# A change to a kernel

A Trainium2 kernel in raw Bass. Each change is traced through the code before it is run; then its result is given, and at the end why.

## The kernel

This version passes the check below. Parts that the changes do not touch are left out, as marked.

~~~python
from contextlib import ExitStack
import concourse.bass as bass
from concourse import mybir
F32 = mybir.dt.float32
BF16 = mybir.dt.bfloat16
I32 = mybir.dt.int32
ALU = mybir.AluOpType
ACT = mybir.ActivationFunctionType
AX_X = mybir.AxisListType.X
P = 128
EPS = 1e-5
TINY = 1e-20
TILES = 4
GROUP = TILES * P
U = 4
KEEP = 3
WIN = 64
BEYOND = 64
WIDE = 256
EARLY = 3
def gnn_kernel(nc, E, x, xt, src, dst, dst_rows, ea, W1, b1, g1, be1, W2, b2, g2, be2, Wl, bl, out):
    N, F = x.shape
    NG, FE = ea.shape[0], ea.shape[1] // 2
    H2 = W2.shape[1] // P
    NT = 25
    PN = N // NT
    NI = NG // U
    assert F == P and FE * 2 == P and NT * PN == N and NG == NI * U and H2 == 2
    assert (NG - 1) * GROUP < E <= NG * GROUP
    YROWS = 25 * P
    NB = (N + WIDE) // WIDE
    NAGG = NB * WIDE
    assert NAGG >= N + WIN and NI % 2 == 0
    CH = 4 * PN
    CHUNKS = [(c, min(CH, N - c)) for c in range(0, N, CH)]
    NC = len(CHUNKS)
    DVE_MEAN = 2
    DVE_RELU = 4
    BATCH = [(t, min(4, NT - t)) for t in range(0, NT, 4)]
    XLOADS = [BATCH[0:1], BATCH[1:2], BATCH[2:4], BATCH[4:]]
    YSAVES = [BATCH[0:2], BATCH[2:4], BATCH[4:6], BATCH[6:]]
    ytab = nc.dram_tensor("ytab", (YROWS, F), F32, kind="Internal").ap()
    h2x_dram = nc.dram_tensor("h2x_dram", (P, H2, N), F32, kind="Internal").ap()
    spill = nc.dram_tensor("spill", (NI, P, TILES * F), F32, kind="Internal").ap()
    rc_dram = nc.dram_tensor("rc_dram", (N,), F32, kind="Internal").ap()
    hot_dram = nc.dram_tensor("hot_dram", (NI, P, U * TILES * WIN), BF16, kind="Internal").ap()
    ctx = ExitStack()
    with ctx:
        def sb(name, shape, dt=F32):
            return ctx.enter_context(nc.sbuf_tensor(name, shape, dt))
        def pb(name, shape):
            return ctx.enter_context(nc.psum_tensor(name, shape, F32))
        def sem(name):
            return ctx.enter_context(nc.semaphore(name))
        GF = TILES * F
        res = sb("res", [P, NI * KEEP * GF])
        work = sb("work", [P, 6, GF])
        away = work[:, 0, :]
# ... lines 59 to 64 left out
        eat = work2
# ... lines 66 to 68 left out
        agg = sb("agg", [P, NAGG])
# ... lines 70 to 75 left out
        w1e = sb("w1e", [P, 2, F])
        iota = sb("iota", [P, WIN])
# ... lines 78 to 80 left out
        col = sb("col", [P, 24])
# ... lines 82 to 84 left out
        RCN = NI // 2 - 5
        XTP = NT // RCN
        RCP = 5
        RCW = N // RCP
        CUTS = [(0, PN // 16 * 16), (PN // 16 * 16, PN)]
        NODEIN = 16 * ((H2 + len(CUTS)) * (RCN + 1) + 3 + 3 * H2)
        TAB = 16 * (len(CUTS) * len(YSAVES) + 1)
# ... lines 92 to 95 left out
        at = NI * KEEP * GF
        def tail(n):
            nonlocal at
            at -= n
            return res[:, at:at + n]
        xt0 = tail(N)
        ysb = tail(NT * F)
        dsti = tail(TILES * NG)
        drow = tail(GROUP)
        drowb = tail(P)
# ... lines 106 to 111 left out
        def head(n):
            nonlocal near
            near += n
            return res[:, near - n:near]
# ... lines 116 to 133 left out
        XP = 10
        XW = XP * NT
        XN = PN // XP
        XLAST = (PN - XN * XP) * NT
        w2x = agg[:, 0:H2 * P]
        h2x = agg[:, 3 * GF:3 * GF + H2 * XW]
        xgt = [agg[:, (1 + k) * GF:(2 + k) * GF] for k in range(2)]
        assert H2 * XW <= 512 and XLAST and XN + 1 <= (NI * KEEP * GF - N) // (KEEP * GF) - 1
        psT = [pb(f"psT{i}", [P, 512]) for i in range(2)]
        psH = [pb(f"psH{i}", [P, GF]) for i in range(2)]
        psC = [pb(f"psC{i}", [P, GF]) for i in range(2)]
        psS = pb("psS", [P, 512])
        psX = pb("psX", [P, 512])
        psA = [psH[0], psH[1], psC[0], psC[1]]
        psP = [psH[0], psH[1], psT[0], psC[1]]
        negu = psX[:, 0:F].unsqueeze(1).broadcast_to([P, TILES, F])
        COLS = [(k, min(512, NAGG - k)) for k in range(0, NAGG, 512)]
        psK = [psT[1], psC[0], psH[0], psH[1]]
        assert NG <= P and WIN * U <= 512
        BANK = [psT[0], psT[1], psS] + psA
        s_x = [sem(f"x_loaded{k}") for k in range(len(XLOADS))]
# ... lines 155 to 157 left out
        s_src = sem("src_loaded")
# ... lines 159 to 163 left out
        s_rowf = sem("rows_as_float")
        s_rowt = sem("rows_turned")
        s_idx = sem("indices_ready")
        s_yps = sem("y_psum")
        s_ysb = sem("y_ready")
        s_zr = sem("zeros_ready")
        s_tab = sem("table_written")
# ... lines 171 to 174 left out
        prod_ready = sem("ea_product_ready")
        gathered = [sem(f"gathered{i}") for i in range(U)]
# ... lines 177 to 179 left out
        h_ready = sem("h_ready")
        sq_ready = sem("sq_ready")
        h_summed = sem("h_summed")
        sq_summed = sem("sq_summed")
        s_folded = sem("sums_folded")
        spilled = sem("spilled")
# ... lines 186 to 190 left out
        cnt_summed = sem("cnt_columns_summed")
# ... lines 192 to 241 left out
        s_out = sem("out_written")
        C_SUM, C_G, C_BE, C_B1, C_M, C_Q, C_V, C_SD, C_R, C_S, C_T, C_U, C_AG = range(13)
        k2 = col[:, 14:20]
        def c(i, n=1):
            return col[:, i:i + n]
        def resg(i, q):
            return res[:, bass.ds((i * KEEP + q) * GF, GF)]
        def slot(i, q):
            return resg(i, q) if q < KEEP else away
        def sq_fold(k):
            return sq[:, 0, k * F:(k + 1) * F]
        def tiles(g):
            return g.rearrange("p (j f) -> p j f", j=TILES)
        def first(i, q, back_by):
            return isinstance(i, int) and U * i + q < back_by
        def normalise(act, b, zv, zov):
            t0, n = BATCH[b]
            act.wait_ge(s_ln, b + 1)
            for t in range(t0, t0 + n):
                act.activation(zov[:, t, :], zv[:, t, :], ACT.Identity, bias=nm3[0:PN, t:t + 1],
                               scale=rs3[0:PN, t:t + 1]).then_inc(s_zo, 1)
        def counts_out(q):
            q.dma_start(cntc[0:PN, :], cnt[0:1, 0:N]).then_inc(s_cc, 16)
        def counts_to_dram(q):
            q.wait_ge(s_rc, 2)
            q.dma_start(rc_dram.rearrange("(p t) -> p t", t=NT), cntc[0:PN, :]).then_inc(s_rcd, 16)
        def counts_back(q, k):
            if k == 0:
                q.wait_ge(s_rcd, 16)
                q.wait_ge(agg_set, 2)
            cut = slice(k * RCW, (k + 1) * RCW)
            q.dma_start(cnt[:, cut], rc_dram[cut].partition_broadcast(P)).then_inc(s_rcb, 16)
        def invert_counts(dve):
            dve.wait_ge(s_cc, 16)
            dve.tensor_scalar(cntc[0:PN, :], cntc[0:PN, :], 1.0, None, ALU.max).then_inc(s_rc, 1)
            dve.wait_ge(s_rc, 1)
            dve.reciprocal(cntc[0:PN, :], cntc[0:PN, :]).then_inc(s_rc, 1)
# ... lines 279 to 324 left out
        def _(sp):
# ... lines 326 to 337 left out
            def load_ea(i, q):
                if not first(i, q, U):
                    sp.wait_ge(prod_ready, U * i + q - U + 1)
                sp.dma_start(eat[:, q, :], ea[bass.ds(i * U + q, 1), :, :].rearrange("g p e -> (g p) e")
                             ).then_inc(ea_loaded[q], 16)
# ... lines 343 to 347 left out
            for part in YSAVES:
                t, n = part[0][0], sum(w for _, w in part)
                done += len(part)
                sp.wait_ge(s_ysb, done)
                for a, b in CUTS:
                    sp.dma_start(yv[a:b, t:t + n, :], ysv[a:b, t:t + n, :]).then_inc(s_tab, 16)
            for k, v in enumerate((g2, be2, b2)):
                for h in range(H2):
                    sp.dma_start(k2[:, 2 * k + h:2 * k + h + 1],
                                 v[h * P:(h + 1) * P].rearrange("(p a) -> p a", a=1)).then_inc(s_nodein, 16)
            def place_counts(i):
                bases = [sp.value_load(basei[0:1, U * i + q:U * i + q + 1], min_val=0, max_val=N) for q in range(U)]
                sp.wait_ge(cnt_copied, i + 1)
                for q in range(U):
                    g = U * i + q
                    sp.dma_start(cnt[g:g + 1, bass.ds(bases[q], WIN)], cnts[:, q * WIN:(q + 1) * WIN]
                                 ).then_inc(cnt_placed, 16)
            sp.wait_ge(s_idx, 1)
            for i in range(1, NI):
                for q in range(U):
                    load_ea(i, q)
                place_counts(i - 1)
            place_counts(NI - 1)
            sp.wait_ge(spilled, 16 * NI)
            sp.wait_ge(hot_saved, 16 * NI)
            sp.wait_ge(s_folded, 3)
            wide = sp.value_load(rowi[0:1, 0:1], min_val=0, max_val=N)
            def load_hot(i, par):
                sp.dma_start((hotb, hotb2)[par][:, :, :].rearrange("p q w -> p (q w)"),
                             hot_dram[bass.ds(i, 1), :, :].rearrange("a p w -> (a p) w")
                             ).then_inc(hot_back[par], 16)
            def load_back(i):
                sp.wait_ge(m_ready, U * i + 1)
                sp.sem_inc(slot_passed, 1)
                sp.wait_ge(reload, 16 * (i + 1))
                sp.sem_inc(slot_passed, 1)
                sp.dma_start(resg(i, 0), spill[bass.ds(i + 1, 1), :, :].rearrange("a p f -> (a p) f")
                             ).then_inc(reload, 16)
            h2v = h2.rearrange("p (h t c) -> p h t c", h=H2, t=NT)
            xnv2 = xn[0:PN, :].rearrange("p (t f) -> p t f", t=NT)
            def load_nodes(k, half):
                for h in range(H2 if half == 0 else 0):
                    sp.dma_start(h2v[:, h, bass.ds(k * XTP, XTP), :],
                                 h2x_dram[:, h, bass.ds(k * XTP * PN, XTP * PN)].rearrange("p (t c) -> p t c", c=PN)
                                 ).then_inc(s_nodein, 16)
                if half == 1:
                    for a, b in CUTS:
                        sp.dma_start(xnv2[a:b, bass.ds(k * XTP, XTP), :],
                                     x[bass.ds(k * XTP * PN, XTP * PN), :].rearrange("(t p) f -> p t f", p=PN)[a:b]
                                     ).then_inc(s_nodein, 16)
            def load_rest():
                for h in range(H2):
                    sp.dma_start(h2v[:, h, RCN * XTP:NT, :],
                                 h2x_dram[:, h, RCN * XTP * PN:N].rearrange("p (t c) -> p t c", c=PN)
                                 ).then_inc(s_nodein, 16)
                for a, b in CUTS:
                    sp.dma_start(xnv2[a:b, RCN * XTP:NT, :],
                                 x[RCN * XTP * PN:N, :].rearrange("(t p) f -> p t f", p=PN)[a:b]).then_inc(s_nodein, 16)
            def load_weights():
                sp.dma_start(w2, W2[F:2 * F, :]).then_inc(s_nodein, 16)
                sp.dma_start(wl.rearrange("p (k c) -> p k c", k=H2), Wl.rearrange("(k p) c -> p k c", k=H2)
                             ).then_inc(s_nodein, 16)
                sp.dma_start(blr[0:PN, :], bl.partition_broadcast(PN)).then_inc(s_nodein, 16)
# ... lines 411 to 417 left out
                def load_step(i, par):
                    sp.wait_ge(hotf_ready, U * (i - 1))
                    sp.sem_inc(slot_passed, 1)
                    load_hot(i, par)
                    load_back(i - 1)
# ... lines 423 to 455 left out
            for b, (t, n) in enumerate(BATCH):
                sp.wait_ge(s_zo, t + n)
                for c0, c1 in CUTS:
                    sp.dma_start(ov[c0:c1, t:t + n, :], zov[c0:c1, t:t + n, :]).then_inc(s_out, 16)
            sp.wait_ge(s_out, 16 * len(CUTS) * len(BATCH))
        @block.gpsimd
        def _(pool):
            pool.memset(ident[:, :], 0.0).then_inc(s_pool, 1)
            pool.wait_ge(s_pool, 1)
            pool.affine_select(out=ident[:, :], in_=ident[:, :], compare_op=ALU.not_equal, fill=1.0, base=0,
                               pattern=[[-1, P]], channel_multiplier=1).then_inc(s_ident, 1)
            pool.memset(zeros, 0.0).then_inc(s_zr, 1)
            pool.iota(iota[:, :], [[1, WIN]], base=0, channel_multiplier=0,
                      allow_small_or_imprecise_dtypes=True)
            pool.memset(onesb[:, :], 1.0)
            pool.memset(onesf, 1.0).then_inc(s_onesf, 1)
            pool.memset(ones[:, :], 1.0)
            pool.memset(epsc[:, :], EPS)
            pool.drain().then_inc(s_set, 1)
            def gather_x(q):
                rows = slot(0, q)
                for j in range(TILES):
                    pool.indirect_dma_start(
                        rows[:, j * F:(j + 1) * F], None, x,
                        bass.IndirectOffsetOnAxis(ap=srci[:, j, q:q + 1], axis=0)
                    ).then_inc(x_gathered[q], 16)
            def gather(i, q):
                g = U * i + q
                if i >= 2:
                    pool.wait_ge(h_ready, g - U + 1)
                if q == KEEP and i:
                    pool.wait_ge(spilled, 16 * i)
                    pool.wait_ge(sq_ready, g - U + 1)
                    pool.wait_ge(h_summed, g - U + 1)
                if (i + 1) * KEEP * GF > NI * KEEP * GF - N and q == 0:
                    pool.wait_ge(x_ps, XN + 1)
                rows = res[:, (i * KEEP + q) * GF:(i * KEEP + q + 1) * GF] if q < KEEP else away
                for j in range(TILES):
                    pool.indirect_dma_start(
                        rows[:, j * F:(j + 1) * F], None, ytab,
                        bass.IndirectOffsetOnAxis(ap=srci[:, j, g:g + 1], axis=0)
                    ).then_inc(gathered[q], 16)
            pool.wait_ge(s_src, 16)
            for q in range(EARLY):
                if q == EARLY - 1:
                    pool.wait_ge(s_yps, len(BATCH))
                gather_x(q)
            pool.wait_ge(s_tab, TAB)
            pool.wait_ge(s_idx, 1)
            for i in range(NI):
                for q in range(EARLY if i == 0 else 0, U):
                    gather(i, q)
            def add_window(i, q):
                g = U * i + q
                base = nc.values_load(basei[0:1, bass.ds(g, 1)], engines=(mybir.EngineType.Pool,), min_val=0,
                                      max_val=N, skip_runtime_bounds_check_because="dst holds node numbers")
                pool.wait_ge(wsum_ready, g + 1)
                if not first(i, q, 1):
                    pool.wait_ge(agg_added, g)
                w = agg[:, bass.ds(base, WIN)]
                pool.tensor_tensor(w, w, wsum[:, q, :], ALU.add).then_inc(agg_added, 1)
# ... lines 517 to 534 left out
        def _(pe):
            pe.wait_ge(s_ident, 1)
            def spread_bases():
                pe.wait_ge(s_rowf, 2)
                pe.matmul(psT[0][:, 0:NG], drowb[0:NG, :], ident[0:NG, 0:NG], start=True, stop=True)
                pe.transpose(psT[1][0:1, 0:NG], rowst[0:NG, 2:3], ident[0:NG, 0:NG]).then_inc(s_rowt, 1)
            xtv = xt0.rearrange("f (t p) -> f t p", t=NT)
            LISTS = len(BATCH) - 1
            for b, (t0, n) in enumerate(BATCH):
                pe.wait_ge(s_x[next(k for k, part in enumerate(XLOADS) if BATCH[b] in part)], 16)
                if b == 0:
                    pe.wait_ge(s_wsgn, 1)
                if b == LISTS:
                    spread_bases()
                if b >= 2:
                    pe.wait_ge(s_ysb, b - 1)
                for t in range(n):
                    last = pe.matmul(psH[b % 2][0:PN, t * F:(t + 1) * F], xtv[:, t0 + t, :], w1x[:, :],
                                     start=True, stop=True)
                last.then_inc(s_yps, 1)
            pe.wait_ge(s_idx, 1)
            pe.wait_ge(s_set, 1)
            pe.wait_ge(s_wsgn, 2)
            def product(i, q):
                g = U * i + q
                pe.wait_ge(ea_loaded[q], 16 * (i + 1))
                if not first(i, q, U):
                    pe.wait_ge(h_ready, g - U + 1)
                for b in range(2):
                    last = pe.matmul(psP[q][:, b * 2 * F:(b + 1) * 2 * F], eat[:, q, b * P:(b + 1) * P],
                                     w1e[:, :, :].rearrange("p a f -> p (a f)"), start=True, stop=True)
                last.then_inc(prod_ready, 1)
            def turn_first(q):
                if q < EARLY:
                    pe.wait_ge(x_gathered[q], 64)
                    if q >= 2:
                        pe.wait_ge(xg_copied, q - 1)
                    for j in range(TILES):
                        last = pe.transpose(psC[q % 2][:, j * P:(j + 1) * P], slot(0, q)[:, j * F:(j + 1) * F],
                                            ident[:, :])
                    last.then_inc(xg_turned, 1)
            def product_first(q):
                pe.wait_ge(ea_loaded[q], 16)
                if q == 0:
                    pe.wait_ge(s_ysb, len(BATCH))
                if q == 2:
                    pe.wait_ge(s_idx, 1)
                for b in range(2):
                    last = pe.matmul(psP[q][:, b * 2 * F:(b + 1) * 2 * F], eat[:, q, b * P:(b + 1) * P],
                                     w1e[:, :, :].rearrange("p a f -> p (a f)"), start=(b == 0), stop=(q >= EARLY and b == 1))
                if q < EARLY:
                    pe.wait_ge(xg_copied, q + 1)
                    for j in range(TILES):
                        last = pe.matmul(psP[q][:, j * F:(j + 1) * F], xgt[q % 2][:, j * P:(j + 1) * P], w1x[:, :],
                                         start=False, stop=(j == TILES - 1))
                last.then_inc(prod_ready, 1)
            def counts(i):
                pe.wait_ge(hotb_ready, U * (i + 1))
                if not (isinstance(i, int) and i == 0):
                    pe.wait_ge(cnt_copied, i)
                for j in range(TILES):
                    last = pe.matmul(psC[0][:, 0:U * WIN].rearrange("p (q w) -> p q w", q=U), onesb[:, :],
                                     hotb[:, :, j * WIN:(j + 1) * WIN], start=(j == 0), stop=(j == TILES - 1))
                last.then_inc(cnt_ps, 1)
            def x_product(k, n):
                if not (isinstance(k, int) and k == 0):
                    pe.wait_ge(x_out, H2 * k)
                for h in range(H2):
                    last = pe.matmul(psT[1][:, h * XW:h * XW + n * NT].rearrange("o (p t) -> o p t", t=NT), w2x[:, h * P:(h + 1) * P],
                                     xtv[:, :, bass.ds(k * XP, n)].rearrange("f t p -> f p t"), start=True, stop=True)
                last.then_inc(x_ps, 1)
            def edge_step(i):
                for q in range(U):
                    product(i, q)
                counts(i)
            turn_first(0)
            for q in range(U):
                if q < U - 1:
                    turn_first(q + 1)
                product_first(q)
            counts(0)
            x_product(0, XP)
            edge_step(1)
            with pe.Fori(2, XN + 1) as i:
                x_product(i - 1, XP)
                edge_step(i)
            x_product(XN, PN - XN * XP)
            with pe.Fori(XN + 1, NI) as i:
                edge_step(i)
            pe.wait_ge(cnt_placed, 16 * NG)
            pe.wait_ge(s_onesf, 1)
            pe.wait_ge(x_out, H2 * (XN + 1))
            pe.wait_ge(h_ready, NG - 2)
            for n, (c0, cw) in enumerate(COLS):
                if n >= len(psK):
                    pe.wait_ge(cnt_whole, n - len(psK) + 1)
                pe.matmul(psK[n % len(psK)][:, 0:cw], onesf[0:NG, :], cnt[0:NG, c0:c0 + cw], start=True, stop=True
                          ).then_inc(cnt_summed, 1)
            for k in range(2):
                pe.wait_ge(s_folded, k + 1)
                last = pe.matmul(psT[0][:, k:k + 1], sq_fold(k), ones[:, :], start=True, stop=True)
            last.then_inc(s_folded, 1)
            pe.wait_ge(s_uin, 1)
            pe.matmul(psX[:, 0:F], onesf, work[:, 3, 0:F], start=True, stop=True).then_inc(s_ups, 1)
            wide = pe.value_load(rowi[0:1, 0:1], min_val=0, max_val=N)
            def window_sum(i, q):
                g = U * i + q
                pe.wait_ge(m_ready, g + 1)
                pe.wait_ge(hotf_ready, g + 1)
                if not first(i, q, 4):
                    pe.wait_ge(wsum_ready, g - 3)
                for j in range(TILES):
                    n = min(WIN + BEYOND, (TILES - j) * WIN)
                    last = pe.matmul(psA[q][:, 0:n], mx[:, q, j * F:(j + 1) * F], hotf[:, q, j * WIN:j * WIN + n],
                                     start=(j == 0), stop=(j == TILES - 1))
                last.then_inc(summed, 1)
# ... lines 651 to 688 left out
            def bias(b):
                for t in range(BATCH[b][1]):
                    pe.matmul(BANK[b][0:PN, t * F:(t + 1) * F], ident[0:PN, 0:PN], blr[0:PN, :], start=(t == 0),
                              stop=False)
# ... lines 693 to 697 left out
            for b, (t0, n) in enumerate(BATCH):
                pe.wait_ge(s_h2r, b + 1 if b < DVE_RELU else H2 * (b + 1) - DVE_RELU)
                pe.wait_ge(s_h2rd, min(b + 1, DVE_RELU))
                for t in range(n):
                    o = BANK[b][0:PN, t * F:(t + 1) * F]
                    for h in range(H2):
                        n0 = h * N + (t0 + t) * PN
                        last = pe.matmul(o, h2r[:, n0:n0 + PN], wl[:, h * F:(h + 1) * F], start=False,
                                         stop=(t == n - 1 and h == H2 - 1))
                last.then_inc(s_ops, 1)
                if 1 <= b < len(BATCH) - 3:
                    bias(b + 3)
        @block.scalar
        def _(act):
            act.dma_start(gbc, g1.partition_broadcast(P)).then_inc(s_w1x, 16)
            act.dma_start(srci[:, :, :], src).then_inc(s_src, 16)
            act.dma_start(w1x[:, :], W1[0:F, :]).then_inc(s_w1x, 16)
            act.dma_start(drow[0:NG, :].bitcast(I32), dst_rows).then_inc(s_rows, 16)
            act.dma_start(dsti.bitcast(I32).rearrange("p (j g) -> p j g", j=TILES), dst).then_inc(s_rows, 16)
            for b, (t, n) in enumerate(BATCH):
                act.wait_ge(s_yps, b + 1)
                act.activation(ysb[0:PN, t * F:(t + n) * F], psH[b % 2][0:PN, 0:n * F], ACT.Copy).then_inc(s_ysb, 1)
            def x_rows_out(q):
                act.wait_ge(xg_turned, q + 1)
                if q >= 2:
                    act.wait_ge(prod_ready, q - 1)
                act.activation(xgt[q % 2], psC[q % 2][:, :], ACT.Copy).then_inc(xg_copied, 1)
            def squares(i, q):
                g = U * i + q
                act.wait_ge(h_ready, g + 1)
                if q == KEEP:
                    act.dma_start(spill[bass.ds(i, 1), :, :].rearrange("a p f -> (a p) f"), away).then_inc(spilled, 16)
                elif q == KEEP - 1:
                    act.wait_ge(hotb_ready, U * i + U)
                    act.dma_start(hot_dram[bass.ds(i, 1), :, :].rearrange("a p w -> (a p) w"),
                                  hotb[:, :, :].rearrange("p q w -> p (q w)")).then_inc(hot_saved, 16)
                if not first(i, q, 2):
                    act.wait_ge(sq_summed, g - 1)
                act.activation(sq[:, q % 2, :], slot(i, q), ACT.Square).then_inc(sq_ready, 1)
            def x_product_out(k, n):
                act.wait_ge(x_ps, k + 1)
                if not (isinstance(k, int) and k == 0):
                    act.wait_ge(x_saved, 16 * k)
                for h in range(H2):
                    act.activation(h2x[:, h * XW:h * XW + n * NT], psT[1][:, h * XW:h * XW + n * NT], ACT.Copy).then_inc(x_out, 1)
                act.wait_ge(x_out, H2 * (k + 1))
                act.dma_start(h2x_dram[:, :, bass.ds(k * XW, n * NT)],
                              h2x.rearrange("p (h c) -> p h c", h=H2)[:, :, 0:n * NT]).then_inc(x_saved, 16)
            def counts_out_row(i):
                act.wait_ge(cnt_ps, i + 1)
                if not (isinstance(i, int) and i == 0):
                    act.wait_ge(cnt_placed, 16 * U * i)
                act.activation(cnts, psC[0][0:1, 0:U * WIN], ACT.Copy).then_inc(cnt_copied, 1)
            def whole_counts(n):
                c0, cw = COLS[n]
                act.wait_ge(cnt_summed, n + 1)
                act.activation(cnt[:, c0:c0 + cw], psK[n % len(psK)][:, 0:cw], ACT.Copy).then_inc(cnt_whole, 1)
            def edge_step(i, k=None, n=XP):
                for q in range(U):
                    if isinstance(i, int) and i == 0 and q + 1 < EARLY:
                        x_rows_out(q + 1)
                    squares(i, q)
                    if q == 0 and not (isinstance(i, int) and i == 0):
                        counts_out_row(i - 1)
                    if isinstance(i, int) and i == NI - 1 and q == 1:
                        counts_out_row(i)
                    if isinstance(i, int) and i == NI - 1 and q == 2:
                        for m in range(len(COLS)):
                            whole_counts(m)
                    if q == 0 and k is not None:
                        x_product_out(k, n)
            x_rows_out(0)
            edge_step(0)
            act.wait_ge(s_tab, TAB)
            edge_step(1, 0)
            with act.Fori(2, XN + 1) as i:
                edge_step(i, i - 1)
            edge_step(XN + 1, XN, PN - XN * XP)
            with act.Fori(XN + 2, NI - 1) as i:
                edge_step(i)
            edge_step(NI - 1)
            def mark_edgeless(half):
                if half == 0:
                    act.wait_ge(cnt_whole, len(COLS))
                    act.wait_ge(x_saved, 16 * (XN + 1))
                cut = slice(half * NAGG // 2, (half + 1) * NAGG // 2)
                act.activation(agg[:, cut], cnt[:, cut], ACT.Relu, bias=ones[:, :], scale=-1.0).then_inc(agg_set, 1)
            mark_edgeless(0)
            act.wait_ge(s_bn1, 4)
# ... lines 787 to 789 left out
            def hot_rows(i, q, par, uses):
                g = U * i + q
                if q == 0:
                    act.wait_ge(hot_back[par], 16 * uses)
                if not first(i, q, 4):
                    act.wait_ge(summed, g - 3)
                act.activation(hotf[:, q, :], (hotb, hotb2)[par][:, q, :], ACT.Copy).then_inc(hotf_ready, 1)
            def window_out(i, q):
                g = U * i + q
                act.wait_ge(summed, g + 1)
                if not first(i, q, 4):
                    act.wait_ge(agg_added, g - 3)
                act.activation(wsum[:, q, :], psA[q][:, 0:WIN], ACT.Copy).then_inc(wsum_ready, 1)
            def spread_step(i, par, uses):
                for q in range(U):
                    hot_rows(i, q, par, uses)
                    if q >= 2:
                        window_out(i, q - 2)
                    elif not (isinstance(i, int) and i == 0):
                        window_out(i - 1, q + 2)
# ... lines 810 to 833 left out
            def relu(n):
                c0, cw = CHUNKS[n]
                for h in range(H2 if n >= DVE_RELU else 1):
                    act.activation(h2r[:, h * N + c0:h * N + c0 + cw], h2[:, h * N + c0:h * N + c0 + cw], ACT.Relu,
                                   bias=colh[:, 12 + h:13 + h], scale=colh[:, 10 + h:11 + h]).then_inc(s_h2r, 1)
# ... lines 839 to 848 left out
        def _(dve):
            chain = [0]
            def link(ins):
                chain[0] += 1
                ins.then_inc(s_dv, 1)
                dve.wait_ge(s_dv, chain[0])
# ... lines 855 to 885 left out
            link(dve.tensor_copy(basei[0:1, :], psT[0][0:1, 0:NG]))
            dve.memset(col[:, C_M:C_M + 1], 0.0).then_inc(s_idx, 1)
            def onehot_b(i, q):
                g = U * i + q
                if q == 0 and not (isinstance(i, int) and i == 0):
                    dve.wait_ge(cnt_ps, i)
                    dve.wait_ge(hot_saved, 16 * i)
                dve.tensor_tensor(hotb[:, q, :].rearrange("p (j w) -> p j w", j=TILES),
                                  iota[:, :].unsqueeze(1).broadcast_to([P, TILES, WIN]),
                                  loc[:, :, bass.ds(g, 1)].broadcast_to([P, TILES, WIN]), ALU.is_equal).then_inc(hotb_ready, 1)
            def make_h(i, q):
                g = U * i + q
                dve.wait_ge(prod_ready, g + 1)
                if isinstance(i, int) and i == 0 and q < EARLY:
                    dve.tensor_copy(slot(i, q), psP[q][:, :]).then_inc(h_ready, 1)
                    return
                dve.wait_ge(gathered[q], 64 * i if q < EARLY else 64 * (i + 1))
                dve.tensor_tensor(slot(i, q), psP[q][:, :], slot(i, q), ALU.add).then_inc(h_ready, 1)
            def sum_h(i, q):
                g = U * i + q
                dve.wait_ge(h_ready, g + 1)
                if not first(i, q, 1):
                    dve.wait_ge(h_summed, g)
                dve.tensor_tensor(psS[:, :], slot(i, q), psS[:, :], ALU.add).then_inc(h_summed, 1)
            def sum_sq(i, q):
                g = U * i + q
                dve.wait_ge(sq_ready, g + 1)
                if not first(i, q, 1):
                    dve.wait_ge(sq_summed, g)
                dve.tensor_tensor(psX[:, :], sq[:, q % 2, :], psX[:, :], ALU.add).then_inc(sq_summed, 1)
            def fold(k, ps):
                dve.tensor_reduce(sq_fold(k), ps[:, :].rearrange("p (j f) -> p f j", j=TILES), AX_X, ALU.add
                                  ).then_inc(s_folded, 1)
            def edge_step(i):
                for q in range(U):
                    make_h(i, q)
                    if isinstance(i, int) and i == NI - 1:
                        for k in range(1, U if q == 0 else 0):
                            onehot_b(i, k)
                    elif q < U - 1:
                        onehot_b(i, q + 1)
                    else:
                        onehot_b(i + 1, 0)
                    sum_h(i, q)
                    if isinstance(i, int) and U * i + q == NG - 1:
                        dve.wait_ge(h_summed, NG)
                        dve.wait_ge(sq_summed, NG - 1)
                        fold(0, psS)
                    sum_sq(i, q)
            dve.wait_ge(s_set, 1)
            dve.wait_ge(s_idx, 1)
            onehot_b(0, 0)
            edge_step(0)
            with dve.Fori(1, NI - 1) as i:
                edge_step(i)
            edge_step(NI - 1)
            dve.wait_ge(sq_summed, NG)
            fold(1, psX)
            def bn(ins):
                bnc[0] += 1
                ins.then_inc(s_bn1, 1)
                dve.wait_ge(s_bn1, bnc[0])
# ... lines 948 to 963 left out
            def maxes(i, q):
                g = U * i + q
                if not first(i, q, 4):
                    dve.wait_ge(summed, g - 3)
                if q < KEEP:
                    hin = resg(i, q)
                else:
                    dve.wait_ge(reload, 16 * (i + 1))
                    hin = back if isinstance(i, int) and i == 0 else resg(i - 1, 0)
                dve.tensor_tensor(tiles(mx[:, q, :]), tiles(hin), negu, ALU.max).then_inc(m_ready, 1)
            def sum_step(i):
                for q in range(U):
                    maxes(i, q)
# ... lines 977 to 1012 left out
            def b2n(ins):
                bn2[0] += 1
                ins.then_inc(s_bn2, 1)
                dve.wait_ge(s_bn2, bn2[0])
# ... lines 1017 to 1045 left out
            def out_relu(b):
                t0, n = BATCH[b]
                dve.wait_ge(s_ops, b + 1)
                dve.scalar_tensor_tensor(out=z[0:PN, t0 * F:(t0 + n) * F], in0=BANK[b][0:PN, 0:n * F], scalar=0.0,
                                         in1=xn[0:PN, t0 * F:(t0 + n) * F], op0=ALU.max, op1=ALU.add).then_inc(s_z, 1)
            def row_stats(b):
                t0, n = BATCH[b]
                dve.wait_ge(s_z, b + 1)
                for t in range(t0, t0 + n):
                    ins = dve.bn_stats(b3[:, t, :], zv[:, t, :])
                ins.then_inc(s_rst, 1)
            def join_stats(b):
                t0, n = BATCH[b]
                dve.wait_ge(s_rst, b + 1)
                for t in range(t0, t0 + n):
                    ins = dve.bn_aggr(m3[:, t, :], b3[:, t, :])
                ins.then_inc(s_rag, 1)
            def rstd(b):
                t0, n = BATCH[b]
                dve.wait_ge(s_sqrt3, b + 1)
                dve.reciprocal(rs3[0:PN, t0:t0 + n], rs3[0:PN, t0:t0 + n]).then_inc(s_rs, 1)
            def shift(b):
                t0, n = BATCH[b]
                dve.wait_ge(s_rs, b + 1)
                dve.scalar_tensor_tensor(out=nm3[0:PN, t0:t0 + n], in0=m3[:, t0:t0 + n, 0], scalar=-1.0,
                                         in1=rs3[0:PN, t0:t0 + n], op0=ALU.mult, op1=ALU.mult).then_inc(s_ln, 1)
            NBT = len(BATCH)
# ... lines 1073 to 1079 left out
_INS = ['x', 'src', 'dst', 'edge_attr_64', 'L0_gnn_W1', 'L0_gnn_b1', 'L0_gnn_g1', 'L0_gnn_be1', 'L0_gnn_W2',
        'L0_gnn_b2', 'L0_gnn_g2', 'L0_gnn_be2', 'L0_gnn_Wl', 'L0_gnn_bl']
def kernel(**inputs):
# ... lines 1083 to 1088 left out
    x, src, dst, ea = (given[name] for name in _INS[:4])
    N, F = x.shape
    E, FE = ea.shape
    NT = 25
    NG = -(-E // GROUP)
    def whole_groups(a, fill):
        return np.concatenate([a, np.full((NG * GROUP - E,) + a.shape[1:], fill, a.dtype)])
    src, dst, ea = whole_groups(src, N), whole_groups(dst, N), whole_groups(ea, 0)
    laid = {
        'x': x,
        'x_turned': x.reshape(N // NT, NT, F).transpose(2, 1, 0),
        'src': src.reshape(NG, P, TILES).transpose(1, 2, 0),
        'dst': dst.reshape(NG, P, TILES).transpose(1, 2, 0),
        'dst_rows': dst.reshape(NG, GROUP),
        'edge_attr': ea.reshape(NG, P, 2, 2, FE).transpose(0, 3, 4, 2, 1).reshape(NG, 2 * FE, 2 * P),
    }
    laid.update((name, given[name]) for name in _INS[4:])
    for name, a in laid.items():
        a = np.ascontiguousarray(a)
        arrays[f"in_{name}"] = a
        args.append(nc.dram_tensor(f"in_{name}", a.shape, mybir.dt.from_np(a.dtype), kind="ExternalInput").ap())
    shape = inputs['x'].shape
    args.append(nc.dram_tensor("out_dram", shape, F32, kind="ExternalOutput").ap())
# ... lines 1112 to 1115 left out
~~~

## The check

Each version is built for the chip and then run in the instruction-level simulator with its race detector on. The run must end, and the outputs must be finite and agree with the reference within bounds. A version can fail by a data race, a semaphore race, a deadlock, NaN or inf, wrong values, a read of memory that it has not written, or a refusal by the build. The simulator fills memory that was never written with NaN and refuses most reads of bytes that still belong to an earlier tile.

## Change 1, to the kernel above

~~~diff
--- before.py
+++ after.py
@@ -17,8 +17,12 @@
 WIN = 64
 BEYOND = 64
 WIDE = 256
+PE_FROM, PE_TO = 1, 19
+PE_TILES = 2
+PORTIONS = [(0, 7), (7, 14), (14, 20), (20, 25)]
+T3 = 20
 EARLY = 3
-def gnn_kernel(nc, E, x, xt, src, dst, dst_rows, ea, W1, b1, g1, be1, W2, b2, g2, be2, Wl, bl, out):
+def gnn_kernel(nc, E, x, xt, src, src_rows, dst, dst_rows, ea, W1, b1, g1, be1, W2, b2, g2, be2, Wl, bl, out):
     N, F = x.shape
     NG, FE = ea.shape[0], ea.shape[1] // 2
     H2 = W2.shape[1] // P
@@ -99,6 +103,11 @@
             at -= n
             return res[:, at:at + n]
         xt0 = tail(N)
+        ypart = tail(3 * NT * F // 2).bitcast(BF16).rearrange("p (k t f) -> p k t f", k=3, t=NT)
+        srcb = tail(PE_TILES * P).bitcast(I32)
+        srcd = tail(PE_TILES * P // 2).bitcast(BF16)
+        hot3 = tail((NT - T3) * PE_TILES * P // 2).bitcast(BF16).rearrange("p (t e) -> p t e", t=NT - T3)
+        assert at >= (PE_TO + 1) * KEEP * GF
         ysb = tail(NT * F)
         dsti = tail(TILES * NG)
         drow = tail(GROUP)
@@ -136,7 +145,11 @@
         XN = PN // XP
         XLAST = (PN - XN * XP) * NT
         w2x = agg[:, 0:H2 * P]
-        h2x = agg[:, 3 * GF:3 * GF + H2 * XW]
+        h2x = agg[:, H2 * P:H2 * P + H2 * XW]
+        hot012 = agg[:, NAGG - T3 * PE_TILES * P // 2:NAGG].bitcast(BF16).rearrange("p (t e) -> p t e", t=T3)
+        assert H2 * P + H2 * XW <= NAGG - T3 * PE_TILES * P // 2 and PORTIONS[-1] == (T3, NT) and len(PORTIONS) == U
+        def node_hot(t):
+            return hot012[0:PN, t, :] if t < T3 else hot3[0:PN, t - T3, :]
         xgt = [agg[:, (1 + k) * GF:(2 + k) * GF] for k in range(2)]
         assert H2 * XW <= 512 and XLAST and XN + 1 <= (NI * KEEP * GF - N) // (KEEP * GF) - 1
         psT = [pb(f"psT{i}", [P, 512]) for i in range(2)]
@@ -145,10 +158,11 @@
         psS = pb("psS", [P, 512])
         psX = pb("psX", [P, 512])
         psA = [psH[0], psH[1], psC[0], psC[1]]
-        psP = [psH[0], psH[1], psT[0], psC[1]]
+        psP = [psH[0], psH[1], psH[0], psH[1]]
+        psG = psT[0][:, 0:PE_TILES * F]
         negu = psX[:, 0:F].unsqueeze(1).broadcast_to([P, TILES, F])
         COLS = [(k, min(512, NAGG - k)) for k in range(0, NAGG, 512)]
-        psK = [psT[1], psC[0], psH[0], psH[1]]
+        psK = [psT[1], psC[0], psC[1]]
         assert NG <= P and WIN * U <= 512
         BANK = [psT[0], psT[1], psS] + psA
         s_x = [sem(f"x_loaded{k}") for k in range(len(XLOADS))]
@@ -164,6 +178,13 @@
         s_rowf = sem("rows_as_float")
         s_rowt = sem("rows_turned")
         s_idx = sem("indices_ready")
+        s_yhi = sem("y_high_part")
+        s_ylow = sem("y_low_parts")
+        src_loaded = sem("src_spread_loaded")
+        src_down = sem("src_less_partition")
+        nodes_hot = sem("node_onehots_ready")
+        nodes_used = sem("node_onehots_used")
+        rows_out = sem("taken_rows_copied")
         s_yps = sem("y_psum")
         s_ysb = sem("y_ready")
         s_zr = sem("zeros_ready")
@@ -242,6 +263,7 @@
         s_out = sem("out_written")
         C_SUM, C_G, C_BE, C_B1, C_M, C_Q, C_V, C_SD, C_R, C_S, C_T, C_U, C_AG = range(13)
         k2 = col[:, 14:20]
+        down = col[:, 20:21]
         def c(i, n=1):
             return col[:, i:i + n]
         def resg(i, q):
@@ -252,6 +274,12 @@
             return sq[:, 0, k * F:(k + 1) * F]
         def tiles(g):
             return g.rearrange("p (j f) -> p j f", j=TILES)
+        def gathers_in(i, taken):
+            if taken:
+                return 16 * (TILES - PE_TILES) * (i + 1) + 16 * PE_TILES * PE_FROM
+            if isinstance(i, int) and i < PE_FROM:
+                return 16 * TILES * (i + 1)
+            return 16 * TILES * (i + 1) - 16 * PE_TILES * (PE_TO - PE_FROM)
         def first(i, q, back_by):
             return isinstance(i, int) and U * i + q < back_by
         def normalise(act, b, zv, zov):
@@ -362,10 +390,18 @@
                     g = U * i + q
                     sp.dma_start(cnt[g:g + 1, bass.ds(bases[q], WIN)], cnts[:, q * WIN:(q + 1) * WIN]
                                  ).then_inc(cnt_placed, 16)
+            def load_src(i):
+                if i > PE_FROM:
+                    sp.wait_ge(src_down, i - PE_FROM)
+                sp.dma_start(srcb, src_rows[i * U + U - 1, GROUP - PE_TILES * P:GROUP].partition_broadcast(P)
+                             ).then_inc(src_loaded, 16)
+            load_src(PE_FROM)
             sp.wait_ge(s_idx, 1)
             for i in range(1, NI):
                 for q in range(U):
                     load_ea(i, q)
+                    if q == 1 and PE_FROM <= i < PE_TO - 1:
+                        load_src(i + 1)
                 place_counts(i - 1)
             place_counts(NI - 1)
             sp.wait_ge(spilled, 16 * NI)
@@ -471,6 +507,7 @@
             pool.memset(onesf, 1.0).then_inc(s_onesf, 1)
             pool.memset(ones[:, :], 1.0)
             pool.memset(epsc[:, :], EPS)
+            pool.iota(down, [[0, 1]], base=0, channel_multiplier=-NT, allow_small_or_imprecise_dtypes=True)
             pool.drain().then_inc(s_set, 1)
             def gather_x(q):
                 rows = slot(0, q)
@@ -490,7 +527,7 @@
                 if (i + 1) * KEEP * GF > NI * KEEP * GF - N and q == 0:
                     pool.wait_ge(x_ps, XN + 1)
                 rows = res[:, (i * KEEP + q) * GF:(i * KEEP + q + 1) * GF] if q < KEEP else away
-                for j in range(TILES):
+                for j in range(TILES - PE_TILES if q == U - 1 and PE_FROM <= i < PE_TO else TILES):
                     pool.indirect_dma_start(
                         rows[:, j * F:(j + 1) * F], None, ytab,
                         bass.IndirectOffsetOnAxis(ap=srci[:, j, g:g + 1], axis=0)
@@ -555,14 +592,29 @@
             pe.wait_ge(s_idx, 1)
             pe.wait_ge(s_set, 1)
             pe.wait_ge(s_wsgn, 2)
-            def product(i, q):
+            def take_rows(i, q):
+                n = U * (i - PE_FROM) + q
+                if q == 0:
+                    pe.wait_ge(rows_out, i - PE_FROM + 1)
+                pe.wait_ge(nodes_hot, n + 1)
+                for t in range(*PORTIONS[q]):
+                    for a in range(PE_TILES):
+                        for k in range(3):
+                            last = pe.matmul(psG[:, a * F:(a + 1) * F], node_hot(t)[:, a * P:(a + 1) * P],
+                                             ypart[0:PN, k, t, :], start=(t == 0 and a == 0 and k == 0), stop=False)
+                last.then_inc(nodes_used, 1)
+            def product(i, q, taking):
                 g = U * i + q
+                onto_rows = taking and q == U - 1
+                if onto_rows:
+                    take_rows(i, q)
                 pe.wait_ge(ea_loaded[q], 16 * (i + 1))
-                if not first(i, q, U):
-                    pe.wait_ge(h_ready, g - U + 1)
+                if not first(i, q, 2):
+                    pe.wait_ge(h_ready, g - 1)
                 for b in range(2):
-                    last = pe.matmul(psP[q][:, b * 2 * F:(b + 1) * 2 * F], eat[:, q, b * P:(b + 1) * P],
-                                     w1e[:, :, :].rearrange("p a f -> p (a f)"), start=True, stop=True)
+                    last = pe.matmul(psG if onto_rows and b else psP[q][:, b * 2 * F:(b + 1) * 2 * F],
+                              eat[:, q, b * P:(b + 1) * P], w1e[:, :, :].rearrange("p a f -> p (a f)"),
+                              start=not (onto_rows and b), stop=True)
                 last.then_inc(prod_ready, 1)
             def turn_first(q):
                 if q < EARLY:
@@ -577,8 +629,8 @@
                 pe.wait_ge(ea_loaded[q], 16)
                 if q == 0:
                     pe.wait_ge(s_ysb, len(BATCH))
-                if q == 2:
-                    pe.wait_ge(s_idx, 1)
+                if q >= 2:
+                    pe.wait_ge(h_ready, q - 1)
                 for b in range(2):
                     last = pe.matmul(psP[q][:, b * 2 * F:(b + 1) * 2 * F], eat[:, q, b * P:(b + 1) * P],
                                      w1e[:, :, :].rearrange("p a f -> p (a f)"), start=(b == 0), stop=(q >= EARLY and b == 1))
@@ -603,28 +655,33 @@
                     last = pe.matmul(psT[1][:, h * XW:h * XW + n * NT].rearrange("o (p t) -> o p t", t=NT), w2x[:, h * P:(h + 1) * P],
                                      xtv[:, :, bass.ds(k * XP, n)].rearrange("f t p -> f p t"), start=True, stop=True)
                 last.then_inc(x_ps, 1)
-            def edge_step(i):
+            def edge_step(i, taking):
                 for q in range(U):
-                    product(i, q)
+                    product(i, q, taking)
+                    if taking and q < U - 1:
+                        take_rows(i, q)
                 counts(i)
+            pe.sem_inc(nodes_used, U)
             turn_first(0)
             for q in range(U):
                 if q < U - 1:
                     turn_first(q + 1)
                 product_first(q)
             counts(0)
+            pe.wait_ge(s_ylow, 2)
             x_product(0, XP)
-            edge_step(1)
+            edge_step(1, True)
             with pe.Fori(2, XN + 1) as i:
                 x_product(i - 1, XP)
-                edge_step(i)
+                edge_step(i, True)
             x_product(XN, PN - XN * XP)
-            with pe.Fori(XN + 1, NI) as i:
-                edge_step(i)
+            with pe.Fori(XN + 1, PE_TO) as i:
+                edge_step(i, True)
+            with pe.Fori(PE_TO, NI) as i:
+                edge_step(i, False)
             pe.wait_ge(cnt_placed, 16 * NG)
             pe.wait_ge(s_onesf, 1)
             pe.wait_ge(x_out, H2 * (XN + 1))
-            pe.wait_ge(h_ready, NG - 2)
             for n, (c0, cw) in enumerate(COLS):
                 if n >= len(psK):
                     pe.wait_ge(cnt_whole, n - len(psK) + 1)
@@ -717,6 +774,9 @@
             for b, (t, n) in enumerate(BATCH):
                 act.wait_ge(s_yps, b + 1)
                 act.activation(ysb[0:PN, t * F:(t + n) * F], psH[b % 2][0:PN, 0:n * F], ACT.Copy).then_inc(s_ysb, 1)
+            act.wait_ge(s_ysb, len(BATCH))
+            act.activation(ypart[0:PN, 0, :, :].rearrange("p t f -> p (t f)"), ysb[0:PN, :], ACT.Copy
+                           ).then_inc(s_yhi, 1)
             def x_rows_out(q):
                 act.wait_ge(xg_turned, q + 1)
                 if q >= 2:
@@ -752,11 +812,29 @@
                 c0, cw = COLS[n]
                 act.wait_ge(cnt_summed, n + 1)
                 act.activation(cnt[:, c0:c0 + cw], psK[n % len(psK)][:, 0:cw], ACT.Copy).then_inc(cnt_whole, 1)
-            def edge_step(i, k=None, n=XP):
+            def less_partition(i):
+                act.wait_ge(src_loaded, 16 * (i - PE_FROM + 1))
+                if not (isinstance(i, int) and i == PE_FROM):
+                    act.wait_ge(nodes_hot, U * (i - PE_FROM))
+                act.activation(srcd, srcb, ACT.Identity, bias=down).then_inc(src_down, 1)
+            def rows_taken(i):
+                act.wait_ge(prod_ready, U * (i + 1))
+                act.wait_ge(spilled, 16 * i)
+                act.wait_ge(h_summed, U * i)
+                act.activation(away[:, GF - PE_TILES * F:GF], psG, ACT.Copy).then_inc(rows_out, 1)
+            def edge_step(i, taken, spread, k=None, n=XP):
                 for q in range(U):
+                    if taken and q == U - 1:
+                        rows_taken(i)
                     if isinstance(i, int) and i == 0 and q + 1 < EARLY:
                         x_rows_out(q + 1)
+                    if isinstance(i, int) and U * i + q == 1:
+                        act.wait_ge(s_ylow, 1)
+                        act.activation(ypart[0:PN, 1, :, :].rearrange("p t f -> p (t f)"), ysb[0:PN, :], ACT.Copy
+                                       ).then_inc(s_yhi, 1)
                     squares(i, q)
+                    if q == 1 and spread:
+                        less_partition(i + 1)
                     if q == 0 and not (isinstance(i, int) and i == 0):
                         counts_out_row(i - 1)
                     if isinstance(i, int) and i == NI - 1 and q == 1:
@@ -767,15 +845,19 @@
                     if q == 0 and k is not None:
                         x_product_out(k, n)
             x_rows_out(0)
-            edge_step(0)
+            act.sem_inc(rows_out, 1)
+            edge_step(0, False, True)
             act.wait_ge(s_tab, TAB)
-            edge_step(1, 0)
+            edge_step(1, True, True, 0)
             with act.Fori(2, XN + 1) as i:
-                edge_step(i, i - 1)
-            edge_step(XN + 1, XN, PN - XN * XP)
-            with act.Fori(XN + 2, NI - 1) as i:
-                edge_step(i)
-            edge_step(NI - 1)
+                edge_step(i, True, True, i - 1)
+            edge_step(XN + 1, True, True, XN, PN - XN * XP)
+            with act.Fori(XN + 2, PE_TO - 1) as i:
+                edge_step(i, True, True)
+            edge_step(PE_TO - 1, True, False)
+            with act.Fori(PE_TO, NI - 1) as i:
+                edge_step(i, False, False)
+            edge_step(NI - 1, False, False)
             def mark_edgeless(half):
                 if half == 0:
                     act.wait_ge(cnt_whole, len(COLS))
@@ -893,14 +975,26 @@
                 dve.tensor_tensor(hotb[:, q, :].rearrange("p (j w) -> p j w", j=TILES),
                                   iota[:, :].unsqueeze(1).broadcast_to([P, TILES, WIN]),
                                   loc[:, :, bass.ds(g, 1)].broadcast_to([P, TILES, WIN]), ALU.is_equal).then_inc(hotb_ready, 1)
-            def make_h(i, q):
+            def make_h(i, q, taken):
                 g = U * i + q
+                n = (TILES - PE_TILES if taken and q == U - 1 else TILES) * F
                 dve.wait_ge(prod_ready, g + 1)
                 if isinstance(i, int) and i == 0 and q < EARLY:
                     dve.tensor_copy(slot(i, q), psP[q][:, :]).then_inc(h_ready, 1)
                     return
-                dve.wait_ge(gathered[q], 64 * i if q < EARLY else 64 * (i + 1))
-                dve.tensor_tensor(slot(i, q), psP[q][:, :], slot(i, q), ALU.add).then_inc(h_ready, 1)
+                dve.wait_ge(gathered[q], 64 * i if q < EARLY else gathers_in(i, taken))
+                if n < GF:
+                    dve.wait_ge(rows_out, i - PE_FROM + 2)
+                dve.tensor_tensor(slot(i, q)[:, 0:n], psP[q][:, 0:n], slot(i, q)[:, 0:n], ALU.add
+                                  ).then_inc(h_ready, 1)
+            def node_onehots(i, q):
+                n = U * (i - PE_FROM) + q
+                if q == 0:
+                    dve.wait_ge(src_down, i - PE_FROM + 1)
+                dve.wait_ge(nodes_used, n + 1)
+                for t in range(*PORTIONS[q]):
+                    last = dve.tensor_scalar(node_hot(t), srcd[0:PN, :], float(t), None, ALU.is_equal)
+                last.then_inc(nodes_hot, 1)
             def sum_h(i, q):
                 g = U * i + q
                 dve.wait_ge(h_ready, g + 1)
@@ -916,9 +1010,22 @@
             def fold(k, ps):
                 dve.tensor_reduce(sq_fold(k), ps[:, :].rearrange("p (j f) -> p f j", j=TILES), AX_X, ALU.add
                                   ).then_inc(s_folded, 1)
-            def edge_step(i):
+            def low_part(k):
+                dve.wait_ge(s_yhi, k + 1)
+                if k == 0:
+                    dve.wait_ge(s_tab, TAB)
+                dve.tensor_tensor((ysb[0:PN, :], ypart[0:PN, 2, :, :].rearrange("p t f -> p (t f)"))[k],
+                                  ysb[0:PN, :], ypart[0:PN, k, :, :].rearrange("p t f -> p (t f)"),
+                                  ALU.subtract).then_inc(s_ylow, 1)
+            def edge_step(i, taken, taking_on):
                 for q in range(U):
-                    make_h(i, q)
+                    make_h(i, q, taken)
+                    if isinstance(i, int) and U * i + q == 1:
+                        low_part(1)
+                    if taken and q < 2:
+                        node_onehots(i, q + 2)
+                    elif taking_on and q >= 2:
+                        node_onehots(i + 1, q - 2)
                     if isinstance(i, int) and i == NI - 1:
                         for k in range(1, U if q == 0 else 0):
                             onehot_b(i, k)
@@ -935,10 +1042,14 @@
             dve.wait_ge(s_set, 1)
             dve.wait_ge(s_idx, 1)
             onehot_b(0, 0)
-            edge_step(0)
-            with dve.Fori(1, NI - 1) as i:
-                edge_step(i)
-            edge_step(NI - 1)
+            low_part(0)
+            edge_step(0, False, True)
+            with dve.Fori(PE_FROM, PE_TO - 1) as i:
+                edge_step(i, True, True)
+            edge_step(PE_TO - 1, True, False)
+            with dve.Fori(PE_TO, NI - 1) as i:
+                edge_step(i, False, False)
+            edge_step(NI - 1, False, False)
             dve.wait_ge(sq_summed, NG)
             fold(1, psX)
             def bn(ins):
@@ -1098,6 +1209,7 @@
         'x': x,
         'x_turned': x.reshape(N // NT, NT, F).transpose(2, 1, 0),
         'src': src.reshape(NG, P, TILES).transpose(1, 2, 0),
+        'src_rows': src.reshape(NG, P, TILES).transpose(0, 2, 1).reshape(NG, GROUP),
         'dst': dst.reshape(NG, P, TILES).transpose(1, 2, 0),
         'dst_rows': dst.reshape(NG, GROUP),
         'edge_attr': ea.reshape(NG, P, 2, 2, FE).transpose(0, 3, 4, 2, 1).reshape(NG, 2 * FE, 2 * P),
~~~

### Trace

1. Hunks in order.
- Constants PE_FROM=1, PE_TO=19, PE_TILES=2, PORTIONS, T3; a `src_rows` argument.
- `res` tail: new ypart, srcb, srcd, hot3 above ysb, with an assert on `at`.
- `agg`: h2x moves to column 256, and hot012 takes the last 2560 columns.
- PSUM: psP uses psH[0]/psH[1] alternately, psG is psT[0] columns 0:256, psK drops psH and takes psC[1].
- Seven semaphores; `down` is col[:,20:21]; gathers_in counts.
- SP: load_src. Pool: iota of `down`, and two tiles fewer for q=3 in steps 1..18.
- PE: take_rows, new product waits, sem_inc(nodes_used,4), wait s_ylow 2, split loops, and the h_ready NG-2 wait removed.
- ACT: ypart parts 0 and 1, less_partition, rows_taken, sem_inc(rows_out,1), split loops.
- DVE: low_part, node_onehots, shortened make_h, split loops. Host: src_rows.

2. Space. ypart takes 3*25*128/2 = 4800 words, which is 9600 bf16. srcb takes 256, srcd 128, hot3 5*256/2 = 640. The sum is 5824 words inside `res`, so SBUF does not grow. `assert at >= 20*1536` depends on N and E, which are not printed; the same holds for NAGG >= 756+2560 = 3316. N=3125 would give NAGG=3328, and NI=26 would give 39936-3125-5824 = 30987 against 30720. Plausible sizes satisfy both.

3. Are ypart, srcb or hot3 overwritten by gathers? All start at `at` or above, at least group 20. gather(20,0) waits h_ready 77, which is make_h(19,0). DVE reaches it after make_h(18,3), which waited for prod_ready of product(18,3), after the last take_rows. Every reader is finished. ysb and the items below it move down, but their last visible reads (low_part(1) for ysb) are in step 0, while gathers reach that height many steps later behind h_ready.

4. agg overlaps. xgt is 512:1024 and 1024:1536. h2x is 256:756 and hot012 starts at 768 for NAGG=3328. Can node_onehots(1,0) overwrite xgt before PE reads it? It runs at DVE step 0, q=2, after make_h(0,2), which waited prod_ready 3. product_first(0..2), the only xgt readers, have then completed. h2x's first write waits x_ps 1, later than them on PE. At the end mark_edgeless waits cnt_whole and x_saved, behind all takes. w2x at 0:256 is untouched.

5. Splitting y. ACT writes part 0 after s_ysb 7. DVE low_part(0) waits s_yhi 1 and the full TAB, so the table DMAs have read ysb before it is changed in place. ACT waits s_ylow 1 and writes part 1; DVE waits s_yhi 2 and writes part 2. PE waits s_ylow 2, which covers all parts. Three bf16 pieces hold fp32 closely enough.

6. One-hots. x_turned puts node p*25+t at (p,t). `down` is -25p, so srcd = src-25p, and integers 0..24 are exact in bf16 while distant ones cannot round into that range. src_rows is laid j*P+p, so 256:512 is tiles 2 and 3, and psG columns a*F match them. Padding src=N hits no partition below PN and yields zero. `down` is written before pool.drain; ACT's first read follows h_ready, and DVE had waited s_set.

7. Accumulation. Only t=a=k=0 of portion 0 has start=True. By the Trainium skill's PSUM page it clears the bank's bits, so a=1's first matmul overwrites and later ones add. product(i,3), b=1, starts False and adds the edge product of tiles 2 and 3; b=0 goes to psH[1] with start=True. PE puts nothing else in psT[0] between. PASS of the old psP[2] use: it moved to psH[0].

8. Bank reuse. product g waits h_ready g-1, so make_h(g-2), the previous reader of that bank, is done. g=4 waits 3, make_h(0,2). product_first(2) waits 1 and product_first(3) waits 2. psG: rows_out starts at 1, take_rows(i,0) waits i, and rows_taken(i) makes i+1, so take_rows(2,0) waits for rows_taken(1). The collision rule is kept.

9. nodes_used begins at 4. node_onehots n waits n+1, so take n-4 is complete: n=0 needs 1, n=4 needs 5, n=71 needs 72 with 68 takes. srcd: less_partition(i) waits nodes_hot 4(i-1), through node_onehots(i-1,3). srcb: load_src(i) waits src_down i-1, so one load is in flight. Step 18 calls no further spreading, and loads reach i=18.

10. Gather counts for q=3: step 0 has 64; step 1 has 96, formula 32*2+32; step 18 has 640, formula 32*19+32; step 19 has 704, formula 1280-576. They agree.

11. `away`. rows_taken(i) writes columns 256:512 after spilled 16i and h_summed 4i; its own Square of (i-1,3) is covered by the wait of squares(i,1) on sq_summed 4i. Pool writes 0:256 concurrently, disjoint. make_h(i,3) waits rows_out i+1 and adds 0:256. squares(i,3) waits h_ready, which follows rows_out, so ACT's read-after-write is covered by a semaphore. Gather(19,3) waits spilled and sq_ready.

12. Deadlock? Step i, middle: ACT at q=1 waits nodes_hot 4i, fed by DVE node_onehots(i,3) after make_h(i,1); its nodes_used wait needs takes up to step i-1, and sum_sq(i,0) needs squares(i,0), already passed. DVE q=2 waits src_down i+1, just given by ACT. PE take_rows(i,3) needs that same (i,3). ACT q=3 waits prod_ready 4(i+1), then DVE proceeds. SP load_src(i+1) needs src_down i from ACT step i-1, and earlier load_ea needs prod_ready from step i-1. Startup: PE product_first(2) needs h_ready 1, behind low_part(0), which needs only TAB and s_yhi. DVE (0,1) needs s_yhi 2, and ACT reaches it after x_rows_out(2), whose turn_first(2) comes before product_first(1). No cycle.

13. Removed h_ready NG-2. psK no longer holds psH. psT[1] is covered by x_out, psC[0] by cnt_copied through cnt_placed, psC[1] by xg_copied 2. n=3 waits cnt_whole 1. The later psT[0] matmul waits s_folded, after make_h(18,3) waited rows_out. The removed s_idx wait stands earlier on PE.

14. Initial sem_incs come first on the same engine that later increments, so no other engine's increments can mix with them. Tail and head allocations in the omitted lines cannot be checked. The riskiest access is hot012 over xgt, closed by make_h(0,2)'s `dve.wait_ge(prod_ready, g + 1)`. No fault was found; the forecast is a pass, with the size asserts as residual risk.

Verdict before the run: it passes the check (chance of passing: 80 in 100).

### Result

The version passed the check. It also gave the right result on a Trainium2 chip.

## Why change 1 passed

A near version failed with a data race:

~~~text
PsumBankConflict: PSUM bank conflict (core 0): PE WRITE(psH0) and the earlier DVE READ(psH0) both use PSUM bank 2, partitions 0-31, and nothing orders them: the earlier instruction is DVE instruction #890 and engine PE is only synchronized with DVE instructions through #887.
Prior Instruction I-6057 : DVE TensorTensor wait:S[gathered2]>=1600 out=[dt.float32@res_set+39424:[[39936, 128], [1, 512]]] in=[dt.float32@psH0_set:[[512, 128], [1, 512]], dt.float32@res_set+39424:[[39936, 128], [1, 512]]] op=AluOpType.add  update:S[h_ready]++1
[cut]
~~~

From that version to this one:

~~~diff
--- before.py
+++ after.py
@@ -163,5 +163,5 @@
         negu = psX[:, 0:F].unsqueeze(1).broadcast_to([P, TILES, F])
         COLS = [(k, min(512, NAGG - k)) for k in range(0, NAGG, 512)]
-        psK = [psT[1], psC[0], psH[0], psH[1]]
+        psK = [psT[1], psC[0], psC[1]]
         assert NG <= P and WIN * U <= 512
         BANK = [psT[0], psT[1], psS] + psA
@@ -683,5 +683,4 @@
             pe.wait_ge(s_onesf, 1)
             pe.wait_ge(x_out, H2 * (XN + 1))
-            pe.wait_ge(h_ready, NG - 2)
             for n, (c0, cw) in enumerate(COLS):
                 if n >= len(psK):
~~~

The riskiest spot is the end of PE's edge loop, because the change moves edge products onto fewer banks: `psP = [psH[0], psH[1], psH[0], psH[1]]`. The third and fourth groups of a step now also leave DVE reading psH banks.

The near version still put count columns in `psK = [psT[1], psC[0], psH[0], psH[1]]` behind `pe.wait_ge(h_ready, NG - 2)`. Its message gives `S[gathered2]>=1600`, which is 64*25, so i=25, q=2 and g=102. A row of 39936 is 26*1536, so NG=104 and the wait is for 102. That covers make_h through g=101, while g=102 still reads psH[0] and needs h_ready 103. In the kernel before the change psP[2] was psT[0], so the last psH reads were g=100 and g=101 and the wait of 102 sufficed.

This version uses `psK = [psT[1], psC[0], psC[1]]`. psT[1] is covered by x_out. psC[0] is covered by cnt_placed, whose SP DMAs follow cnt_copied. psC[1] no longer holds edge products, and PE's waits on xg_copied cover its last reader on ACT. The removed wait therefore protects nothing there. The rule comes from the message, and the Trainium skill's "PSUM — Partial Sum Buffer" agrees: two engines on one bank and quadrant must be ordered.

The trace in hindsight. Step 13 decided it: it lists the end-of-loop banks without psH and names an ordering wait for each. Step 8 supports it with the new h_ready g-1 wait. The trace did not work out that the old NG-2 wait had become one group short for psH[0]; the near run shows that. Step 2 rested on sizes not printed, and the build settles its two asserts. The near message gives 39936 = 26*1536, matching the NI guessed there; N stays unprinted. The result also settles the deadlock question of step 12 for this run. The chip run shows the right result there too.

To carry over. When a change makes later groups reuse a PSUM bank, recount each constant wait such as `NG - 2` that guards another writer of that bank against its new last reader.
